# A change to a kernel

A Trainium2 kernel in raw Bass. Each change is traced through the code before it is run; then its result is given, and at the end why.

## The inputs

The reference program's inputs, by name, type and shape:

~~~text
x: float32 [32, 56, 128]
ctx_1024: float32 [32, 1500, 128]
mask_BxSxS2_bk1: bool [32, 56, 1500]
g_xattn: float32 [2]
g_ffn: float32 [2]
L0_xattn_Wq: float32 [128, 128]
L0_xattn_Wk: float32 [128, 128]
L0_xattn_Wv: float32 [128, 128]
L0_xattn_Wp: float32 [128, 128]
L0_xattn_bp: float32 [128]
L0_xattn_lq1: float32 [4]
L0_xattn_lk1: float32 [4]
L0_xattn_lq2: float32 [4]
L0_xattn_lk2: float32 [4]
L0_xattn_subln_w: float32 [8]
L0_ffn_router_w: float32 [8, 128]
L0_ffn_router_b: float32 [8]
L0_ffn_w_up: float32 [8, 256, 128]
L0_ffn_w_down: float32 [8, 128, 256]
L0_ffn_shared_w_up: float32 [1, 256, 128]
L0_ffn_shared_w_down: float32 [1, 128, 256]
L1_xattn_Wq: float32 [128, 128]
L1_xattn_bq: float32 [128]
L1_xattn_Wk: float32 [128, 128]
L1_xattn_bk: float32 [128]
L1_xattn_Wv: float32 [128, 128]
L1_xattn_bv: float32 [128]
L1_xattn_Wo: float32 [128, 128]
L1_xattn_bo: float32 [128]
L1_ffn_w12: float32 [8, 512, 128]
L1_ffn_w3: float32 [8, 128, 256]
L1_ffn_gate_w: float32 [8, 128]
~~~

## The kernel

This version passes the check below. Parts that the changes do not touch are left out, as marked.

~~~python
import math
from contextlib import ExitStack
import numpy as np
import concourse.bass as bass
from concourse import mybir
F32 = mybir.dt.float32
F16 = mybir.dt.float16
U8 = mybir.dt.uint8
ALU = mybir.AluOpType
ACT = mybir.ActivationFunctionType
AX = mybir.AxisListType
B, SQ, D, SK = 32, 56, 128, 1500
TOKENS = B * SQ
TT = 2 * SQ
NTT = TOKENS // TT
CH = 4
NCH = NTT // CH
CW = CH * TT
VH, VD = 16, 8
KT = 125
NKT = SK // KT
THIRD = 4
NTHIRD = NKT // THIRD
TK = THIRD * KT
NE = 8
FF = 256
EPS = 1e-5
# ... lines 28 to 31 left out
SLOTS = 3
# ... lines 33 to 35 left out
        self.heads, self.hd = heads, hd
        self.group_dims = group_dims
        self.groups = D // group_dims
        self.group_heads = group_dims // hd
        self.group_cols = self.group_heads * SQ
        self.masked = masked
# ... lines 42 to 48 left out
        self.pieces = self.pair_tiles * NTHIRD
        self.o_cols = self.cols // 4
        self.uses_f = 2
L0 = Layer("L0", 32, 4, 32, False)
L1 = Layer("L1", 16, 8, 16, True)
def at_least(eng, sem, value):
    if isinstance(value, int) and value <= 0:
        return
    eng.wait_ge(sem, value)
def build(nc, a, out):
    ctx = ExitStack()
    with ctx:
        def sb(name, shape, dt=F32):
            return ctx.enter_context(nc.sbuf_tensor(name, shape, dt))
        def sem(name):
            return ctx.enter_context(nc.semaphore(name))
        score_ps = [ctx.enter_context(nc.psum_tensor(f"score_ps{i}", [128, 2, 512], F32)) for i in range(2)]
        max_ps = [ctx.enter_context(nc.psum_tensor(f"max_ps{i}", [128, 512], F32)) for i in range(2)]
        acc_ps = ctx.enter_context(nc.psum_tensor("acc_ps", [128, 512], F32))
        spare_ps = ctx.enter_context(nc.psum_tensor("spare_ps", [128, 512], F32))
        bank = [score_ps[0][:, 0, :], score_ps[0][:, 1, :], score_ps[1][:, 0, :], score_ps[1][:, 1, :],
                max_ps[0][:, :], max_ps[1][:, :], acc_ps[:, :], spare_ps[:, :]]
        X = sb("X", [TT, NTT, D])
# ... lines 72 to 74 left out
        neg_half = sb("neg_half", [128, 64])
        tg = sb("tg", [128, 4])
        lam = sb("lam", [SQ, 16])
        keep = sb("keep", [TT, NTT])
        small = {n: sb(n, s) for n, s in (
# ... lines 80 to 86 stand in the diff
        qstack = [sb(f"qstack{i}", [128, L0.cols], F16) for i in range(SLOTS)]
        vext = [sb(f"vext{i}", [KT, NKT, VH // 2, 32]) for i in range(SLOTS)]
        probs = [sb(f"probs{i}", [KT, 2 * 896]) for i in range(2)]
        ctx_in = sb("ctx_in", [KT, NKT, D])
        ctxT = sb("ctxT", [128, SK])
# ... lines 92 to 105 stand in the diff
        rms = sb("rms", [SQ, 2, VH])
        attn_n = sb("attn_n", [SQ, VH, VD])
        s_in = sem("inputs_loaded")
        s_set = sem("vector_setup")
        s_tanh = sem("tanh_done")
# ... lines 111 to 127 left out
        with nc.Block() as block:
# ... lines 129 to 142 left out
            def _(dve):
# ... lines 144 to 153 left out
                for i in range(2):
                    link(nc.vector.tensor_scalar(small[f"WpT{i}"][:, :], small[f"WpT{i}"][:, :], tg[:, i:i + 1], None, ALU.mult))
                    link(nc.vector.tensor_scalar(small[f"bp{i}"][:, :], small[f"bp{i}"][:, :], tg[0:TT, i:i + 1], None, ALU.mult))
                    link(nc.vector.tensor_scalar(small[f"WkT{i}"][:, :], small[f"WkT{i}"][:, :], QK_UP, None, ALU.mult))
                link(nc.vector.tensor_scalar(small["bk1"][:, :], small["bk1"][:, :], QK_UP, None, ALU.mult))
            @block.scalar
            def _(act):
# ... lines 161 to 171 stand in the diff
        project(T, 0)
        normalise(T, "norm0f", None)
        feed_forward(T, 0)
        normalise(T, "norm1", 1)
        attend(T, L1)
# ... lines 177 to 185 left out
def apart(eng):
    eng.nop(nofuse=True)
def chain(eng, s):
    count = [0]
    def link(instruction):
        count[0] += 1
        instruction.then_inc(s, 1)
        eng.wait_ge(s, count[0])
# ... lines 194 to 202 left out
def normalise(T, tag, layer):
    nc, a, sem, bank = T["nc"], T["a"], T["sem"], T["bank"]
    X, XnT, ident, small = T["X"], T["XnT"], T["ident"], T["small"]
# ... lines 206 to 211 left out
    s_xn = sem(tag + "_normalised")
    s_xt = sem(tag + "_transposed")
    s_xnt = sem(tag + "_xnt_ready")
    s_qn = sem(tag + "_queries_projected")
    s_qs = sem(tag + "_queries_scaled")
# ... lines 217 to 233 stand in the diff
            def wide(v):
                return v.unsqueeze(2).to_broadcast([TT, CH, D])
            def first(c):
                x = X[:, CH * c:CH * c + CH, :]
                s = [st[:, k, CH * c:CH * c + CH] for k in range(6)]
# ... lines 239 to 256 left out
            if layer == 1:
# ... lines 258 to 261 left out
                for c in range(NCH):
                    dve.wait_ge(s_qn, c + 1)
                    dst = xn[:, CH * c:CH * c + CH, :]
                    ps = bank[4 + c][0:TT, :].rearrange("p (t d) -> p t d", t=CH)
                    bq = small["bq1"][:, :].unsqueeze(1).to_broadcast([TT, CH, D])
                    link(nc.vector.tensor_tensor(dst, ps, bq, ALU.add))
                    nc.vector.tensor_tensor(dst, dst, wide(keep[:, CH * c:CH * c + CH]), ALU.mult).then_inc(s_qs, 1)
# ... lines 269 to 275 stand in the diff
                pool.wait_ge(s_var, c + 1)
                nc.gpsimd.tensor_tensor(st[:, 4, CH * c:CH * c + CH], st[:, 3, CH * c:CH * c + CH],
                                        T["neg_half"][0:TT, 0:CH], ALU.pow).then_inc(s_rstd, 1)
        @block.tensor
        def _(pe):
            for c in range(NCH):
                pe.wait_ge(s_xn, c + 1)
                for t in range(CH):
                    last = nc.tensor.transpose(bank[c][:, TT * t:TT * t + TT], xn[:, CH * c + t, :], ident[0:TT, 0:TT])
# ... lines 285 to 287 left out
            for c in range(NCH):
                pe.wait_ge(s_xnt, c + 1)
                for t in range(CH):
                    last = nc.tensor.matmul(bank[4 + c][0:TT, D * t:D * t + D],
# ... lines 292 to 294 left out
            for c in range(NCH):
                pe.wait_ge(s_qs, c + 1)
                for t in range(CH):
                    last = nc.tensor.transpose(bank[c][:, TT * t:TT * t + TT], xn[:, CH * c + t, :], ident[0:TT, 0:TT])
                last.then_inc(s_qt, 1)
        @block.scalar
        def _(act):
# ... lines 302 to 306 left out
            if layer == 0:
                for c in range(NCH):
                    act.wait_ge(s_qn, c + 1)
                    nc.scalar.activation(xn[:, CH * c:CH * c + CH, :].rearrange("p t d -> p (t d)"), bank[4 + c][0:TT, :],
                                         ACT.Copy, scale=head_scale).then_inc(s_qs, 1)
            for c in range(NCH):
                act.wait_ge(s_qt, c + 1)
                nc.scalar.activation(T["qh"][:, CW * c:CW * c + CW], bank[c][:, 0:CW], ACT.Copy).then_inc(s_qh, 1)
def attend(T, L):
# ... lines 316 to 324 stand in the diff
    qstack = [T["qstack"][i][:, 0:L.cols].rearrange("p (g c) -> p g c", g=NG) for i in range(SLOTS)]
    Wk, Wv = small[f"WkT{layer}"], small[f"WvT{layer}"]
    R = L.rows
    S = heads_sets = L.heads // VH
    s_const = sem(L.name + "_constant_rows")
    s_ctx = sem(L.name + "_context_loaded")
# ... lines 331 to 345 stand in the diff
    s_av = sem(L.name + "_weighted_values_done")
    s_piece = sem(L.name + "_max_scores_ready")
    s_red = sem(L.name + "_max_reduced")
    s_neg = sem(L.name + "_negative_max_ready")
# ... lines 350 to 367 stand in the diff
        return sorted(uses, key=lambda u: where[u])
    FULL = len(spare_uses(True, True, True))
    PROLOGUE = 2 * len(prep) + 1
    FIRST = PROLOGUE + len(prep) + 1
    LOOPS = (B - 5) // SLOTS
    class At:
        def __init__(self, j, c):
            self.j, self.c = j, c
            self.n = j * SLOTS + c
            self.slot = c % SLOTS
            self.turn = j + c // SLOTS
        def plus(self, d):
            return At(self.j, self.c + d)
    def iterations(eng, body, prologue=None, epilogue=None):
        if prologue:
            prologue()
        body(At(0, 0), PROLOGUE, spare_uses(False, True, True), False, True, True)
        with eng.Fori(0, LOOPS) as j:
            for c in range(1, 1 + SLOTS):
                at = At(j, c)
                body(at, (at.n - 1) * FULL + FIRST, spare_uses(True, True, True), True, True, True)
        before = FIRST + SLOTS * LOOPS * FULL
        for n in range(SLOTS * LOOPS + 1, B):
            has_m, has_p = n + 1 < B, n + 2 < B
            uses = spare_uses(True, has_m, has_p)
            body(At(0, n), before, uses, True, has_m, has_p)
            before += len(uses)
        if epilogue:
            epilogue(before)
    def copied_out(at, kind, i):
        p = at.plus(2)
        return {"T": (s_ctxT, NTHIRD * p.n + i + 1), "K": (s_kl, NTHIRD * p.n + i + 1),
                "V": (s_v, NTHIRD * p.n + i + 1), "M": (s_mr, at.n + 2),
# ... lines 401 to 411 stand in the diff
            for i in range(SLOTS):
                for g in range(NG):
                    sp.dma_start(kstack[i][R - 2:R, g, :], a["ones_rows"]).then_inc(s_const, 16)
                if L.masked:
                    for g in range(NG):
                        sp.dma_start(qstack[i][3 * GD:3 * GD + SQ, g, :], a["big_ident"]).then_inc(s_const, 16)
            sp.wait_ge(s_const, CONST)
            def load(at):
                sp.dma_start(ctx_in[:, :, :],
                             a["ctx"][bass.ds(at.n, 1), :, :].rearrange("b (p t) d -> (b p) t d", t=NKT)).then_inc(s_ctx, 16)
# ... lines 422 to 445 stand in the diff
                    row = L.score_rows + part
                    sp.dma_start(T["qstack"][at.slot][row:row + 1, 0:L.cols],
# ... lines 448 to 457 stand in the diff
                if has_p:
# ... lines 459 to 484 stand in the diff
                        pool.wait_ge(s_ks[prev.slot], K_INC * (prev.turn + 1))
                    apart(pool)
# ... lines 487 to 502 stand in the diff
            def use(at, kind, i, before):
                if before:
                    pe.wait_ge(*copied_out(*before))
                p = at.plus(2)
                if kind == "T":
                    if i == 0:
                        pe.wait_ge(s_ctx, 16 * (p.n + 1))
                    for t in range(THIRD):
                        last = nc.tensor.transpose(spare_ps[:, KT * t:KT * t + KT], ctx_in[:, THIRD * i + t, :], ident[0:KT, 0:KT])
# ... lines 512 to 515 left out
                if kind == "V":
                    for t in range(THIRD):
                        k = TK * i + KT * t
                        last = nc.tensor.matmul(spare_ps[0:KT, D * t:D * t + D], ctxT[:, k:k + KT], Wv[:, :], start=True, stop=True)
# ... lines 520 to 523 left out
                if kind == "F":
                    pe.wait_ge(s_os, at.n)
                    apart(pe)
                    for b in range(2 * S):
                        k = (i * 2 * S + b) * SQ
                        last = nc.tensor.transpose(spare_ps[0:SQ, 128 * b:128 * b + 128], out_sb[:, k:k + SQ], ident[:, :])
                    last.then_inc(s_ready, 1)
                if kind == "A":
                    pe.wait_ge(s_attn, at.n)
                    apart(pe)
                    nc.tensor.transpose(spare_ps[:, 0:SQ], attn_n[:, :, :].rearrange("q h d -> q (h d)"), ident[0:SQ, 0:SQ]).then_inc(s_ready, 1)
            def search(at, p):
                u, third = p // NTHIRD, p % NTHIRD
# ... lines 537 to 543 stand in the diff
                                 start=True, stop=True).then_inc(s_piece, 1)
            def scores(at, t, h):
                number = (at.n * NKT + t) * H + h
                at_least(pe, s_exp, number - 1)
                if t == 0 and h == 0:
                    pe.wait_ge(s_mrow[at.slot], M_INC * (at.turn + 1))
                buf = score_ps[number_parity(t, h)]
                for k in range(L.half_groups):
                    g = h * L.half_groups + k
                    per_bank = L.half_groups // 2
                    o = (k % per_bank) * GC
                    last = nc.tensor.matmul(buf[0:KT, k // per_bank, o:o + GC], kstack[at.slot][0:R, g, KT * t:KT * t + KT],
                                            qstack[at.slot][0:R, g, :], start=True, stop=True)
# ... lines 557 to 576 stand in the diff
                    for kind, i in prep:
                        use(At(0, n - 2), kind, i, before)
                        before = (At(0, n - 2), kind, i)
# ... lines 580 to 585 stand in the diff
                    nonlocal before
# ... lines 587 to 609 stand in the diff
                    before = (At(0, B), kind, i)
            iterations(pe, body, prologue, epilogue)
        @block.scalar
# ... lines 613 to 619 stand in the diff
                    nc.scalar.activation(ctxT[:, TK * i:TK * i + TK], spare_ps[:, 0:TK], ACT.Copy).then_inc(s_ctxT, 1)
                if kind == "K":
                    if i == 0 and not (isinstance(p.n, int) and p.n == 0):
                        prev = p.plus(-1)
                        act.wait_ge(s_ks[prev.slot], K_INC * (prev.turn + 1))
                    if L is L0:
                        nc.scalar.activation(khl[:, 0, TK * i:TK * i + TK], spare_ps[:, 0:TK], ACT.Copy).then_inc(s_kh, 1)
                    else:
                        nc.scalar.activation(khl[:, 0, TK * i:TK * i + TK], spare_ps[:, 0:TK], ACT.Identity,
                                             bias=small["bk1"][:, :]).then_inc(s_kh, 1)
                if kind == "V":
# ... lines 631 to 636 stand in the diff
                number = (at.n * NKT + t) * H + h
                act.wait_ge(s_scores, number + 1)
                if h == 0:
                    at_least(act, s_av, at.n * NKT + t - 1)
                nc.scalar.activation(probs[t % 2][:, 896 * h:896 * h + 896].rearrange("k (b c) -> k b c", b=2),
                                     score_ps[(t * H + h) % 2][0:KT, :, 0:448], ACT.Exp, scale=EXP_SCALE).then_inc(s_exp, 1)
# ... lines 643 to 645 left out
            def prologue():
# ... lines 647 to 651 left out
            def body(at, base, uses, has_f, has_m, has_p):
                for t in range(NKT):
# ... lines 654 to 659 left out
                    for kind, i, number in at_step(uses, base, t, 1):
                        drain(at, kind, i, number)
            def epilogue(before):
                copy_output(B)
# ... lines 664 to 676 stand in the diff
                    p = at.plus(2)
                    dve.wait_ge(s_kh, NTHIRD * p.n + i + 1)
                    if L is L0:
                        nc.vector.tensor_tensor(khl[:, 1, TK * i:TK * i + TK], spare_ps[:, 0:TK],
                                                khl[:, 0, TK * i:TK * i + TK], ALU.subtract).then_inc(s_kl, 1)
                    else:
                        nc.vector.scalar_tensor_tensor(khl[:, 1, TK * i:TK * i + TK], spare_ps[:, 0:TK], small["bk1"][:, :],
                                                       khl[:, 0, TK * i:TK * i + TK], ALU.add, ALU.subtract).then_inc(s_kl, 1)
                if kind == "M":
                    m = at.plus(1)
                    high, low = max_rows[0:L.pair_tiles, 0, :], max_rows[0:L.pair_tiles, 1, :]
                    nc.vector.tensor_scalar(high, spare_ps[0:L.pair_tiles, 0:TT], 1.0 / BIG, None, ALU.mult).then_inc(s_high, 1)
# ... lines 689 to 733 stand in the diff
                                     AX.X).then_inc(s_red, 1)
                if p == L.pieces - 1:
                    dve.wait_ge(s_red, (at.n + 1) * L.pieces)
                    nc.vector.tensor_reduce(neg_max[:, 0:L.pair_tiles], max_part[:, 0:L.pair_tiles, :], AX.X, ALU.max,
                                            negate=True).then_inc(s_neg, 1)
            def prologue():
                number = 0
                for n in range(2):
                    for kind, i in prep:
                        drain(At(0, n - 2), kind, i, number)
                        number += 1
# ... lines 745 to 768 stand in the diff
    s_x = sem(f"p{layer}_bias_added")
    with nc.Block() as block:
        @block.tensor
        def _(pe):
            for c in range(NCH):
                for t in range(CH):
                    k = CW * c + TT * t
                    last = nc.tensor.matmul(bank[c][0:TT, D * t:D * t + D], T["attnT"][:, k:k + TT], small[f"WpT{layer}"][:, :],
# ... lines 777 to 788 left out
def feed_forward(T, layer):
    nc, a, sem, bank, X, XnT, small = T["nc"], T["a"], T["sem"], T["bank"], T["X"], T["XnT"], T["small"]
# ... lines 791 to 794 left out
    UB = 2 if gated else 3
    DB = 2 if gated else 3
# ... lines 797 to 817 left out
    row = T["probs"][1][0:TT, :]
# ... lines 819 to 957 left out
def kernel(**inputs):
# ... lines 959 to 961 left out
    arrays = {
# ... lines 963 to 968 left out
        "lk2": x["L0_xattn_lk2"], "routerT0": x["L0_ffn_router_w"].T, "router_b": x["L0_ffn_router_b"],
        "routerT1": x["L1_ffn_gate_w"].T,
        "wup0": np.concatenate([x["L0_ffn_w_up"], x["L0_ffn_shared_w_up"]]).transpose(2, 0, 1),
        "wdn0": np.concatenate([x["L0_ffn_w_down"], x["L0_ffn_shared_w_down"]]).reshape(NE + 1, D, FF // 128, 128).transpose(3, 0, 2, 1),
# ... lines 973 to 980 stand in the diff
    }
    nc = bacc.Bacc("TRN2", target_bir_lowering=False, num_devices=1)
    feeds, aps = {}, {}
    for name, array in arrays.items():
# ... lines 985 to 991 left out
~~~

## The check

Each version is built for the chip and then run in the instruction-level simulator with its race detector on. The run must end, and the outputs must be finite and agree with the reference within bounds. A version can fail by a data race, a semaphore race, a deadlock, NaN or inf, wrong values, a read of memory that it has not written, or a refusal by the build. The simulator fills memory that was never written with NaN and refuses most reads of bytes that still belong to an earlier tile.

## Change 1, to the kernel above

~~~diff
--- before.py
+++ after.py
@@ -80,7 +80,7 @@
             ("WqT0", [128, D]), ("WkT0", [128, D]), ("WvT0", [128, D]), ("WpT0", [128, D]),
             ("WqT1", [128, D]), ("WkT1", [128, D]), ("WvT1", [128, D]), ("WpT1", [128, D]),
             ("bp0", [TT, D]), ("bp1", [TT, D]), ("bq1", [TT, D]), ("bv1", [SQ, D]), ("bk1", [128, 1]),
-            ("subln", [128, 1]), ("headsel0", [128, L0.group_heads]), ("headsel1", [128, L1.group_heads]),
+            ("subln", [128, 1]), ("headsel0", [3 * L0.group_dims, L0.group_heads]), ("headsel1", [3 * L1.group_dims, L1.group_heads]),
             ("routerT0", [128, NE]), ("routerT1", [128, NE]), ("router_b", [TT, NE]), ("desc", [TT, NE]))}
         ks_words = L1.groups * SK
         kstack = [sb(f"kstack{i}", [128, ks_words], F16) for i in range(SLOTS)]
@@ -92,14 +92,15 @@
         khl = sb("khl", [128, 2, SK], F16)
         qh = sb("qh", [128, TOKENS], F16)
         ql = sb("ql", [128, TOKENS], F16)
-        qblock = [sb(f"qblock{i}", [128, L0.group_cols], F16) for i in range(2)]
+        qrows = sb("qrows", [128, L1.groups, SQ], F16)
         mask_in = sb("mask_in", [SQ, SK], U8)
         mask_big = sb("mask_big", [SQ, SK], F16)
         out_sb = sb("out_sb", [128, L0.o_cols])
         max_part = sb("max_part", [TT, 16, NTHIRD])
         neg_max = sb("neg_max", [TT, 16])
         max_rows = sb("max_rows", [16, 2, TT], F16)
-        rden = sb("rden", [SQ, 2, 2, 4])
+        turned = sb("turned", [SQ, 2, 512])
+        rden = sb("rden", [SQ, 2, 4, 4])
         heads_out = sb("heads_out", [SQ, 2, VH, VD])
         attn = sb("attn", [SQ, VH, VD])
         attn_sq = sb("attn_sq", [SQ, VH, VD])
@@ -161,11 +162,13 @@
                 act.wait_ge(s_tanh, 1)
                 nc.scalar.activation(lam_s[:, 2:4], lam_s[:, 0:2], ACT.Exp).then_inc(s_tanh, 1)
                 nc.scalar.activation(tg[:, :], tg[:, :], ACT.Tanh).then_inc(s_tanh, 1)
-        T = dict(nc=nc, a=a, sem=sem, bank=bank, score_ps=score_ps, max_ps=max_ps, acc_ps=acc_ps, spare_ps=spare_ps,
+        q_dram = nc.dram_tensor("q_parts", (2, D, TOKENS), F16).ap()
+        k_dram = nc.dram_tensor("k_parts", (2, D, SK), F16).ap()
+        T = dict(nc=nc, a=a, q_dram=q_dram, k_dram=k_dram, sem=sem, bank=bank, score_ps=score_ps, max_ps=max_ps, acc_ps=acc_ps, spare_ps=spare_ps,
                  X=X, XnT=XnT, attnT=attnT, ident=ident, neg_half=neg_half, tg=tg, small=small, kstack=kstack,
                  qstack=qstack, vext=vext, probs=probs, ctx_in=ctx_in, ctxT=ctxT, khl=khl, qh=qh, ql=ql,
-                 qblock=qblock, mask_in=mask_in, mask_big=mask_big, out_sb=out_sb, max_part=max_part,
-                 neg_max=neg_max, max_rows=max_rows, rden=rden, heads_out=heads_out, attn=attn, attn_sq=attn_sq,
+                 qrows=qrows, mask_in=mask_in, mask_big=mask_big, out_sb=out_sb, max_part=max_part,
+                 neg_max=neg_max, max_rows=max_rows, turned=turned, rden=rden, heads_out=heads_out, attn=attn, attn_sq=attn_sq,
                  rms=rms, attn_n=attn_n, neg_lam=lam_s[:, 5:6], keep=keep, sb=sb, ctx=ctx)
         normalise(T, "norm0", 0)
         attend(T, L0)
@@ -217,17 +220,25 @@
     s_qt = sem(tag + "_queries_transposed")
     s_qh = sem(tag + "_query_high_ready")
     s_mask = sem(tag + "_mask_loaded")
+    s_ql = sem(tag + "_query_low_ready")
+    s_qd = sem(tag + "_queries_stored")
     head_scale = QK_UP * (L0.hd, L1.hd)[layer or 0] ** -0.5
     mask_row = T["kstack"][0][0:TT, :].bitcast(U8)
     MT = 4
     with nc.Block() as block:
-        if layer == 1:
+        if layer is not None:
             @block.sync
             def _(sp):
-                src = a["mask"].rearrange("(t p) k -> p t k", p=TT)
-                for c in range(NTT // MT):
-                    sp.dma_start(mask_row[:, c * MT * SK:(c + 1) * MT * SK].rearrange("p (t k) -> p t k", t=MT)
-                                 if c < 4 else None, src[:, MT * c:MT * c + MT, :]).then_inc(s_mask, 16)
+                if layer == 1:
+                    src = a["mask"].rearrange("(t p) k -> p t k", p=TT)
+                    for c in range(NTT // MT):
+                        sp.dma_start(mask_row[:, c * MT * SK:(c + 1) * MT * SK].rearrange("p (t k) -> p t k", t=MT),
+                                     src[:, MT * c:MT * c + MT, :]).then_inc(s_mask, 16)
+                sp.wait_ge(s_qh, NCH)
+                sp.dma_start(T["q_dram"][0, :, :], T["qh"][:, :]).then_inc(s_qd, 16)
+                sp.wait_ge(s_ql, NCH)
+                sp.dma_start(T["q_dram"][1, :, :], T["ql"][:, :]).then_inc(s_qd, 16)
+                sp.wait_ge(s_qd, 32)
         @block.vector
         def _(dve):
             link = chain(dve, sem(tag + "_chain"))
@@ -269,7 +280,7 @@
             for c in range(NCH):
                 dve.wait_ge(s_qh, c + 1)
                 nc.vector.tensor_tensor(T["ql"][:, CW * c:CW * c + CW], bank[c][:, 0:CW],
-                                        T["qh"][:, CW * c:CW * c + CW], ALU.subtract)
+                                        T["qh"][:, CW * c:CW * c + CW], ALU.subtract).then_inc(s_ql, 1)
         @block.gpsimd
         def _(pool):
             for c in range(NCH):
@@ -316,9 +327,9 @@
     nc, a, sem, ident, small = T["nc"], T["a"], T["sem"], T["ident"], T["small"]
     score_ps, max_ps, acc_ps, spare_ps = T["score_ps"], T["max_ps"], T["acc_ps"], T["spare_ps"]
     probs, ctx_in, ctxT, khl, vext = T["probs"], T["ctx_in"], T["ctxT"], T["khl"], T["vext"]
-    qblock, mask_in, mask_big, out_sb = T["qblock"], T["mask_in"], T["mask_big"], T["out_sb"]
+    qrows, mask_in, mask_big, out_sb = T["qrows"], T["mask_in"], T["mask_big"], T["out_sb"]
     max_part, neg_max, max_rows = T["max_part"], T["neg_max"], T["max_rows"]
-    rden, heads_out, attn, attn_sq, rms, attn_n = (T[k] for k in ("rden", "heads_out", "attn", "attn_sq", "rms", "attn_n"))
+    turned, rden, heads_out, attn, attn_sq, rms, attn_n = (T[k] for k in ("turned", "rden", "heads_out", "attn", "attn_sq", "rms", "attn_n"))
     layer = 0 if L is L0 else 1
     GD, NG, GC, H = L.group_dims, L.groups, L.group_cols, L.halves
     kstack = [T["kstack"][i][:, 0:NG * SK].rearrange("p (g k) -> p g k", g=NG) for i in range(SLOTS)]
@@ -331,15 +342,17 @@
     s_mask = sem(L.name + "_mask_loaded")
     s_big = sem(L.name + "_mask_scaled")
     s_ks = [sem(f"{L.name}_kstack_filled{i}") for i in range(SLOTS)]
-    s_qs = [sem(f"{L.name}_qstack_filled{i}") for i in range(SLOTS)]
+    s_qr = sem(L.name + "_query_rows_loaded")
+    s_kd = sem(L.name + "_keys_stored")
     s_mrow = [sem(f"{L.name}_maximum_rows_filled{i}") for i in range(SLOTS)]
     s_ctxT = sem(L.name + "_ctxT_ready")
     s_kh = sem(L.name + "_key_high_ready")
     s_kl = sem(L.name + "_key_low_ready")
     s_v = sem(L.name + "_values_ready")
-    s_qb = sem(L.name + "_qblock_ready")
+    s_qs = sem(L.name + "_qstack_ready")
     s_ready = sem(L.name + "_spare_filled")
-    s_turned = sem(L.name + "_heads_normalised")
+    s_turned = sem(L.name + "_turned_output_ready")
+    s_rden = sem(L.name + "_reciprocals_ready")
     s_at = sem(L.name + "_attnT_ready")
     s_scores = sem(L.name + "_scores_ready")
     s_exp = sem(L.name + "_probs_ready")
@@ -350,18 +363,18 @@
     s_mr = sem(L.name + "_max_split")
     s_os = sem(L.name + "_output_copied")
     s_attn = sem(L.name + "_attention_normalised")
-    s_ms = sem(L.name + "_mean_square_ready")
-    s_rs = sem(L.name + "_rms_ready")
     CONST = 16 * SLOTS * NG * (2 if L.masked else 1)
-    K_INC = 16 * (3 * NG + (NG if L.masked else 0))
-    Q_INC = 16 * 3 * NG
+    K_INC = 16 * (3 + 1 if L.masked else 3 * NG)
+    Q_INC = 16 * 3
     M_INC = 32
     LAST = NKT - 1
     prep = [("T", 0), ("K", 0), ("T", 1), ("K", 1), ("T", 2), ("K", 2), ("V", 0), ("V", 1), ("V", 2)]
-    where = {("T", 0): (0, 0), ("K", 0): (0, 1), ("T", 1): (1, 0), ("K", 1): (1, 1), ("T", 2): (2, 0), ("K", 2): (2, 1),
-             ("F", 0): (3, 0), ("F", 1): (3, 1), ("V", 0): (4, 0), ("V", 1): (4, 1), ("V", 2): (5, 0), ("A", 0): (5, 1),
-             ("M", 0): (10 if H == 2 else 9, 0)}
-    per_step = 5 if H == 2 else 3
+    where = {("T", 0): (0, 0), ("K", 0): (1, 0), ("F", 0): (1, 1), ("T", 1): (2, 0), ("F", 1): (2, 1), ("K", 1): (3, 0),
+             ("T", 2): (4, 0), ("K", 2): (5, 0), ("V", 0): (6, 0), ("V", 1): (7, 0), ("V", 2): (8, 0), ("A", 0): (9, 0),
+             ("M", 0): (9, 1)}
+    per_step = L.pieces // NKT
+    AHEAD = 3
+    early = AHEAD * per_step
     turnaround = [("F", i) for i in range(L.uses_f)] + [("A", 0)]
     def spare_uses(has_f, has_m, has_p):
         uses = (prep if has_p else []) + (turnaround if has_f else []) + ([("M", 0)] if has_m else [])
@@ -401,11 +414,11 @@
                 "F": (s_turned, (at.n - 1) * L.uses_f + i + 1), "A": (s_at, at.n)}[kind]
     def at_step(uses, base, t, side):
         return [(kind, i, base + k) for k, (kind, i) in enumerate(uses) if where[kind, i] == (t, side)]
-    def pieces_of(t, part):
-        first = min(t * per_step, L.pieces)
-        last = min((t + 1) * per_step, L.pieces)
-        cut = min(first + (2 if H == 2 else 1), last)
-        return range(first, cut) if part == 0 else range(cut, last)
+    def searched(at, t, k):
+        if k >= per_step:
+            return []
+        d, p = (1, early + t * per_step + k) if t < NKT - AHEAD else (2, (t - NKT + AHEAD) * per_step + k)
+        return [] if isinstance(at.n, int) and at.n + d >= B else [(at.plus(d), p)]
     with nc.Block() as block:
         @block.sync
         def _(sp):
@@ -422,24 +435,29 @@
                 if L.masked:
                     at_least(sp, s_big, at.n)
                     sp.dma_start(mask_in[:, :], a["mask"][bass.ds(at.n * SQ, SQ), :]).then_inc(s_mask, 16)
-            def fill_q(at):
-                sp.wait_ge(s_qb, at.n + 1)
+            def load_q(at):
+                at_least(sp, s_qs, at.n)
                 apart(sp)
-                at_least(sp, s_scores, (at.n - 2) * NKT * H)
-                for g in range(NG):
-                    for row, part in ((0, 0), (GD, 1), (2 * GD, 0)):
-                        sp.dma_start(qstack[at.slot][row:row + GD, g, :],
-                                     qblock[part][GD * g:GD * g + GD, 0:GC]).then_inc(s_qs[at.slot], 16)
+                for row, part in ((0, 0), (GD, 1), (2 * GD, 0)):
+                    sp.dma_start(qrows[row:row + GD, 0:NG, :],
+                                 T["q_dram"][part, :, bass.ds(at.n * SQ, SQ)].rearrange("(g r) q -> r g q", g=NG)).then_inc(s_qr, 16)
             def fill_k(at):
                 sp.wait_ge(s_kl, NTHIRD * (at.n + 1))
-                for g in range(NG):
+                if L.masked:
+                    apart(sp)
+                    sp.dma_start(T["k_dram"].rearrange("a p k -> p a k"), khl[:, :, :]).then_inc(s_kd, 16)
+                    sp.wait_ge(s_kd, 16 * (at.n + 1))
+                    for row, part in ((0, 0), (GD, 0), (2 * GD, 1)):
+                        sp.dma_start(kstack[at.slot][row:row + GD, :, :],
+                                     T["k_dram"][part, :, :].rearrange("(g r) k -> r g k", g=NG)).then_inc(s_ks[at.slot], 16)
+                for g in range(0 if L.masked else NG):
                     for row, part in ((0, 0), (GD, 0), (2 * GD, 1)):
                         sp.dma_start(kstack[at.slot][row:row + GD, g, :],
                                      khl[GD * g:GD * g + GD, part, :]).then_inc(s_ks[at.slot], 16)
                 if L.masked:
                     sp.wait_ge(s_big, at.n + 1)
-                    for g in range(NG):
-                        sp.dma_start(kstack[at.slot][3 * GD:3 * GD + SQ, g, :], mask_big[:, :]).then_inc(s_ks[at.slot], 16)
+                    sp.dma_start(kstack[at.slot][3 * GD:3 * GD + SQ, :, :],
+                                 mask_big[:, :].unsqueeze(1).to_broadcast([SQ, NG, SK])).then_inc(s_ks[at.slot], 16)
             def fill_m(at):
                 sp.wait_ge(s_mr, at.n + 1)
                 for part in range(2):
@@ -448,10 +466,11 @@
                                  max_rows[0:L.pair_tiles, part, :]).then_inc(s_mrow[at.slot], 16)
             def prologue():
                 load(At(0, 0))
+                load_q(At(0, 0))
                 for n in range(2):
                     sp.wait_ge(s_ctxT, NTHIRD * (n + 1))
                     load(At(0, n + 1))
-                    fill_q(At(0, n))
+                    load_q(At(0, n + 1))
                     fill_k(At(0, n))
                 fill_m(At(0, 0))
             def body(at, base, uses, has_f, has_m, has_p):
@@ -459,26 +478,28 @@
                     sp.wait_ge(s_ctxT, NTHIRD * (at.n + 3))
                     if not (isinstance(at.n, int) and at.n + 3 >= B):
                         load(at.plus(3))
-                    fill_q(at.plus(2))
                     fill_k(at.plus(2))
+                    if not (isinstance(at.n, int) and at.n + 3 >= B):
+                        load_q(at.plus(3))
                 if has_m:
                     fill_m(at.plus(1))
             iterations(sp, body, prologue)
+        s_chain = sem(L.name + "_normalisation_chain")
+        s_high = sem(L.name + "_max_high_ready")
+        LINKS = 2 * S + (8 if L is L0 else 0)
+        def turned_view(x, h):
+            return turned[:, :, 0:256 * S].rearrange("q i (s a j e) -> q i s a j e", s=S, a=2, j=4)[:, :, x, h, :, :]
         @block.gpsimd
         def _(pool):
             sel = small[f"headsel{layer}"]
             def prepare(at):
                 prev = at.plus(-1)
-                if not (isinstance(at.n, int) and at.n == 0):
-                    pool.wait_ge(s_qs[prev.slot], Q_INC * (prev.turn + 1))
-                apart(pool)
-                for part, src in enumerate((T["qh"], T["ql"])):
-                    q = src[:, bass.ds(at.n * SQ, SQ)]
-                    last = nc.gpsimd.tensor_tensor(
-                        qblock[part][:, 0:GC].rearrange("p (h q) -> p h q", q=SQ),
-                        q.unsqueeze(1).to_broadcast([128, L.group_heads, SQ]),
-                        sel[:, :].unsqueeze(2).to_broadcast([128, L.group_heads, SQ]), ALU.mult)
-                last.then_inc(s_qb, 1)
+                pool.wait_ge(s_qr, Q_INC * (at.n + 1))
+                at_least(pool, s_scores, (at.n - 2) * NKT * H)
+                nc.gpsimd.tensor_tensor(
+                    qstack[at.slot][0:3 * GD, :, :].rearrange("r g (h q) -> r g h q", q=SQ),
+                    qrows[0:3 * GD, 0:NG, :].unsqueeze(2).to_broadcast([3 * GD, NG, L.group_heads, SQ]),
+                    sel[:, :].unsqueeze(1).unsqueeze(3).to_broadcast([3 * GD, NG, L.group_heads, SQ]), ALU.mult).then_inc(s_qs, 1)
                 if L.masked:
                     pool.wait_ge(s_mask, 16 * (at.n + 1))
                     if not (isinstance(at.n, int) and at.n == 0):
@@ -487,16 +508,41 @@
                     nc.gpsimd.tensor_scalar(mask_big[:, :].rearrange("q (t p) -> q t p", t=NKT),
                                             mask_in[:, :].rearrange("q (p t) -> q t p", t=NKT),
                                             -BIG, None, ALU.mult).then_inc(s_big, 1)
-            def rms_power(n):
+            def finish(n):
+                count = [0]
+                def link(instruction):
+                    count[0] += 1
+                    instruction.then_inc(s_chain, 1)
+                    pool.wait_ge(s_chain, (n - 1) * LINKS + count[0])
+                pool.wait_ge(s_rden, n * 2)
+                for h in range(2):
+                    for x in range(S):
+                        ins = nc.gpsimd.tensor_tensor(
+                            heads_out[:, x, :, :].rearrange("q (i j a) d -> q i j a d", i=2, a=2)[:, :, :, h, :],
+                            turned_view(x, h)[:, :, :, 16 * h:16 * h + VD],
+                            rden[:, h, :, :].rearrange("q (i s) j -> q i s j", i=2)[:, :, x, :].unsqueeze(3).to_broadcast([SQ, 2, 4, VD]),
+                            ALU.mult)
+                        link(ins)
                 if L is L0:
-                    pool.wait_ge(s_ms, n)
-                    nc.gpsimd.tensor_tensor(rms[:, 1, :], rms[:, 0, :], T["neg_half"][0:SQ, 0:VH], ALU.pow).then_inc(s_rs, 1)
+                    link(nc.gpsimd.tensor_scalar(attn[:, :, :], heads_out[:, 1, :, :], T["neg_lam"], None, ALU.mult))
+                    link(nc.gpsimd.tensor_tensor(attn[:, :, :], attn[:, :, :], heads_out[:, 0, :, :], ALU.add))
+                    link(nc.gpsimd.tensor_tensor(attn_sq[:, :, :], attn[:, :, :], attn[:, :, :], ALU.mult))
+                    for w in (4, 2, 1):
+                        link(nc.gpsimd.tensor_tensor(attn_sq[:, :, 0:w], attn_sq[:, :, 0:w], attn_sq[:, :, w:2 * w], ALU.add))
+                    link(nc.gpsimd.tensor_scalar(rms[:, 0, :], attn_sq[:, :, 0], 1.0 / VD, EPS, ALU.mult, ALU.add))
+                    link(nc.gpsimd.tensor_tensor(rms[:, 1, :], rms[:, 0, :], T["neg_half"][0:SQ, 0:VH], ALU.pow))
+                    nc.gpsimd.tensor_tensor(attn_n[:, :, :], attn[:, :, :], rms[:, 1, :].unsqueeze(2).to_broadcast([SQ, VH, VD]),
+                                            ALU.mult).then_inc(s_attn, 1)
+                else:
+                    nc.gpsimd.tensor_tensor(attn_n[:, :, :].rearrange("q h d -> q (h d)"),
+                                            heads_out[:, 0, :, :].rearrange("q h d -> q (h d)"),
+                                            small["bv1"][:, :], ALU.add).then_inc(s_attn, 1)
             def body(at, base, uses, has_f, has_m, has_p):
                 if has_p:
                     prepare(at.plus(2))
                 if has_f:
-                    rms_power(at.n)
-            iterations(pool, body, lambda: (prepare(At(0, 0)), prepare(At(0, 1))), lambda before: rms_power(B))
+                    finish(at.n)
+            iterations(pool, body, lambda: (prepare(At(0, 0)), prepare(At(0, 1))), lambda before: finish(B))
         @block.tensor
         def _(pe):
             pe.wait_ge(s_const, CONST)
@@ -537,7 +583,7 @@
                 g = u * TT // GC
                 if p == 0:
                     pe.wait_ge(s_ks[at.slot], K_INC * (at.turn + 1))
-                    pe.wait_ge(s_qs[at.slot], Q_INC * (at.turn + 1))
+                    pe.wait_ge(s_qs, at.n + 1)
                 at_least(pe, s_red, at.n * L.pieces + p - 1)
                 nc.tensor.matmul(max_ps[p % 2][0:TT, 0:TK], T["qstack"][at.slot][0:L.score_rows, TT * u:TT * u + TT],
                                  kstack[at.slot][0:L.score_rows, g, TK * third:TK * third + TK],
@@ -557,20 +603,21 @@
                 last.then_inc(s_scores, 1)
             def number_parity(t, h):
                 return (t * H + h) % 2
-            def weigh(at, t):
-                pe.wait_ge(s_exp, (at.n * NKT + t + 1) * H)
-                if t == 0:
-                    at_least(pe, s_os, at.n)
-                    pe.wait_ge(s_v, NTHIRD * (at.n + 1))
-                for i in range(2):
-                    for j in range(4):
-                        u = 4 * i + j
-                        moving = probs[t % 2][:, 0:S * 896].rearrange("k (s c) -> k s c", s=S)[:, :, TT * u:TT * u + TT]
-                        last = nc.tensor.matmul(
-                            acc_ps[32 * j:32 * j + 32, TT * S * i:TT * S * (i + 1)].rearrange("p (s c) -> p s c", s=S),
-                            vext[at.slot][:, t, u, :], moving, start=(t == 0 and i == 0), stop=(t == LAST),
-                            skip_group_check=True)
-                last.then_inc(s_av, 1)
+            def weigh(at, t, i):
+                if i == 0:
+                    pe.wait_ge(s_exp, (at.n * NKT + t + 1) * H)
+                    if t == 0:
+                        at_least(pe, s_os, at.n)
+                        pe.wait_ge(s_v, NTHIRD * (at.n + 1))
+                for j in range(4):
+                    u = 4 * i + j
+                    moving = probs[t % 2][:, 0:S * 896].rearrange("k (s c) -> k s c", s=S)[:, :, TT * u:TT * u + TT]
+                    last = nc.tensor.matmul(
+                        acc_ps[32 * j:32 * j + 32, TT * S * i:TT * S * (i + 1)].rearrange("p (s c) -> p s c", s=S),
+                        vext[at.slot][:, t, u, :], moving, start=(t == 0 and i == 0), stop=(t == LAST),
+                        skip_group_check=True)
+                if i == 1:
+                    last.then_inc(s_av, 1)
             def prologue():
                 before = None
                 for n in range(2):
@@ -580,6 +627,8 @@
                 for p in range(L.pieces):
                     search(At(0, 0), p)
                 use(At(0, -1), "M", 0, before)
+                for p in range(early):
+                    search(At(0, 1), p)
             def body(at, base, uses, has_f, has_m, has_p):
                 before = (at.plus(-1), "M", 0)
                 def step_uses(t, side):
@@ -587,23 +636,25 @@
                     for kind, i, _ in at_step(uses, base, t, side):
                         use(at, kind, i, before)
                         before = (at, kind, i)
+                def step_search(t, k):
+                    for ahead, p in searched(at, t, k):
+                        search(ahead, p)
                 for t in range(NKT):
                     step_uses(t, 0)
                     for h in range(H):
                         scores(at, t, h)
-                        if h == 0 and has_m:
-                            for p in pieces_of(t, 0):
-                                search(at.plus(1), p)
-                    if t:
-                        weigh(at, t - 1)
-                    elif has_f:
-                        weigh(at.plus(-1), LAST)
-                    if has_m:
-                        for p in pieces_of(t, 1):
-                            search(at.plus(1), p)
-                    step_uses(t, 1)
+                        step_search(t, h)
+                    for i in range(2):
+                        if t:
+                            weigh(at, t - 1, i)
+                        elif has_f:
+                            weigh(at.plus(-1), LAST, i)
+                        if i == 0:
+                            step_uses(t, 1)
+                        step_search(t, H + i)
             def epilogue(base):
-                weigh(At(0, B - 1), LAST)
+                for i in range(2):
+                    weigh(At(0, B - 1), LAST, i)
                 before = (At(0, B - 1), "A", 0)
                 for kind, i in turnaround:
                     use(At(0, B), kind, i, before)
@@ -613,7 +664,7 @@
         def _(act):
             def drain(at, kind, i, number):
                 p = at.plus(2)
-                if kind in "MF":
+                if kind == "M":
                     return
                 act.wait_ge(s_ready, number + 1)
                 if kind == "T":
@@ -631,6 +682,10 @@
                     nc.scalar.activation(
                         vext[p.slot][:, THIRD * i:THIRD * i + THIRD, :, :].rearrange("k t u (a e) -> k t (u a) e", a=2)[:, :, :, 0:VD],
                         spare_ps[0:KT, :].rearrange("k (t h d) -> k t h d", t=THIRD, d=VD), ACT.Copy).then_inc(s_v, 1)
+                if kind == "F":
+                    if i == 0 and not (isinstance(at.n, int) and at.n == 1):
+                        act.wait_ge(s_attn, at.n - 1)
+                    nc.scalar.activation(turned[:, i, 0:256 * S], spare_ps[0:SQ, 0:256 * S], ACT.Copy).then_inc(s_turned, 1)
                 if kind == "A":
                     nc.scalar.activation(T["attnT"][:, bass.ds((at.n - 1) * SQ, SQ)], spare_ps[:, 0:SQ], ACT.Copy).then_inc(s_at, 1)
             def exps(at, t, h):
@@ -664,13 +719,10 @@
                 for k, (kind, i) in enumerate(turnaround):
                     drain(At(0, B), kind, i, before + k)
             iterations(act, body, prologue, epilogue)
-        s_chain = sem(L.name + "_normalisation_chain")
-        s_high = sem(L.name + "_max_high_ready")
-        LINKS = L.uses_f * 3 + (3 if L is L0 else 0)
         @block.vector
         def _(dve):
             def drain(at, kind, i, number):
-                if kind in "TVA":
+                if kind in "TVAF":
                     return
                 dve.wait_ge(s_ready, number + 1)
                 if kind == "K":
@@ -689,45 +741,12 @@
                     dve.wait_ge(s_high, m.n + 1)
                     nc.vector.scalar_tensor_tensor(low, high, -BIG, spare_ps[0:L.pair_tiles, 0:TT],
                                                    ALU.mult, ALU.add).then_inc(s_mr, 1)
-                if kind == "F":
-                    link = linked(at)
-                    turned = spare_ps[0:SQ, 0:256 * S].rearrange("q (s a j e) -> q s a j e", s=S, a=2, j=4)
-                    for h in range(2):
-                        link(nc.vector.reciprocal(rden[:, h, 0:S, :], turned[:, :, h, :, 16 * h + VD]))
-                    for h in range(2):
-                        last = nc.vector.tensor_tensor(
-                            heads_out[:, 0:S, :, :].rearrange("q s (i j a) d -> q s i j a d", i=2, a=2)[:, :, i, :, h, :],
-                            turned[:, :, h, :, 16 * h:16 * h + VD],
-                            rden[:, h, 0:S, :].unsqueeze(3).to_broadcast([SQ, S, 4, VD]), ALU.mult)
-                        if h == 0:
-                            link(last)
-                    last.then_inc(s_turned, 1)
-                    if i == L.uses_f - 1:
-                        dve.wait_ge(s_turned, at.n * L.uses_f)
-                        if L is L0:
-                            link(nc.vector.scalar_tensor_tensor(attn[:, :, :], heads_out[:, 1, :, :], T["neg_lam"],
-                                                                heads_out[:, 0, :, :], ALU.mult, ALU.add))
-                            link(nc.vector.tensor_tensor(attn_sq[:, :, :], attn[:, :, :], attn[:, :, :], ALU.mult))
-                            link(nc.vector.reduce_sum(rms[:, 0, :], attn_sq[:, :, :], AX.X))
-                            nc.vector.tensor_scalar(rms[:, 0, :], rms[:, 0, :], 1.0 / VD, EPS, ALU.mult, ALU.add).then_inc(s_ms, 1)
-            links = {}
-            def linked(at):
-                if links.get("at") is not at:
-                    links.update(at=at, count=0)
-                def link(instruction):
-                    links["count"] += 1
-                    instruction.then_inc(s_chain, 1)
-                    dve.wait_ge(s_chain, (at.n - 1) * LINKS + links["count"])
-                return link
-            def finish(at):
-                if L is L0:
-                    dve.wait_ge(s_rs, at.n)
-                    nc.vector.tensor_tensor(attn_n[:, :, :], attn[:, :, :], rms[:, 1, :].unsqueeze(2).to_broadcast([SQ, VH, VD]),
-                                            ALU.mult).then_inc(s_attn, 1)
-                else:
-                    nc.vector.tensor_tensor(attn_n[:, :, :].rearrange("q h d -> q (h d)"),
-                                            heads_out[:, 0, :, :].rearrange("q h d -> q (h d)"),
-                                            small["bv1"][:, :], ALU.add).then_inc(s_attn, 1)
+            def reciprocals(n):
+                dve.wait_ge(s_turned, n * L.uses_f)
+                for h in range(2):
+                    t5 = turned[:, :, 0:256 * S].rearrange("q i (s a j e) -> q i s a j e", s=S, a=2, j=4)
+                    nc.vector.reciprocal(rden[:, h, 0:2 * S, :].rearrange("q (i s) j -> q i s j", i=2),
+                                         t5[:, :, :, h, :, 16 * h + VD]).then_inc(s_rden, 1)
             def reduce_piece(at, p):
                 dve.wait_ge(s_piece, at.n * L.pieces + p + 1)
                 nc.vector.reduce_max(max_part[:, p // NTHIRD, p % NTHIRD:p % NTHIRD + 1], max_ps[p % 2][0:TT, 0:TK],
@@ -745,24 +764,21 @@
                 for p in range(L.pieces):
                     reduce_piece(At(0, 0), p)
                 drain(At(0, -1), "M", 0, number)
+                for p in range(early):
+                    reduce_piece(At(0, 1), p)
             def body(at, base, uses, has_f, has_m, has_p):
                 for t in range(NKT):
                     for kind, i, number in at_step(uses, base, t, 0):
                         drain(at, kind, i, number)
-                    if has_m:
-                        for p in (*pieces_of(t, 0), *pieces_of(t, 1)):
-                            reduce_piece(at.plus(1), p)
-                    if t == where["A", 0][0] and has_f:
-                        finish(at)
-                    for kind, i, number in at_step(uses, base, t, 1):
-                        drain(at, kind, i, number)
-            def epilogue(before):
-                for k, (kind, i) in enumerate(turnaround):
-                    if kind == "A":
-                        finish(At(0, B))
-                    drain(last_at, kind, i, before + k)
-            last_at = At(0, B)
-            iterations(dve, body, prologue, epilogue)
+                    for k in range(H + 2):
+                        if k == H:
+                            for kind, i, number in at_step(uses, base, t, 1):
+                                drain(at, kind, i, number)
+                            if t == where["F", 1][0] + 1 and has_f:
+                                reciprocals(at.n)
+                        for ahead, p in searched(at, t, k):
+                            reduce_piece(ahead, p)
+            iterations(dve, body, prologue, lambda before: reciprocals(B))
 def project(T, layer):
     nc, sem, bank, X, small = T["nc"], T["sem"], T["bank"], T["X"], T["small"]
     s_ps = sem(f"p{layer}_projected")
@@ -973,8 +989,8 @@
         "wup1": x["L1_ffn_w12"].transpose(2, 0, 1),
         "wdn1": x["L1_ffn_w3"].reshape(NE, D, FF // 128, 128).transpose(3, 0, 2, 1),
         "ident": np.eye(128, dtype=np.float32),
-        "headsel0": (np.arange(D)[:, None] // L0.hd % L0.group_heads == np.arange(L0.group_heads)).astype(np.float32),
-        "headsel1": (np.arange(D)[:, None] // L1.hd % L1.group_heads == np.arange(L1.group_heads)).astype(np.float32),
+        **{f"headsel{i}": np.tile(np.arange(L.group_dims)[:, None] // L.hd == np.arange(L.group_heads), (3, 1)).astype(np.float32)
+           for i, L in enumerate((L0, L1))},
         "ones_rows": np.repeat(np.array([[BIG], [1.0]], np.float16), SK, axis=1),
         "big_ident": np.tile(np.eye(SQ) * BIG, L1.group_heads).astype(np.float16),
         "desc": np.arange(NE, 0, -1).astype(np.float32),
~~~

### Trace

1. Hunks in order.
 - `headsel0/1` shrink to `3 * group_dims` rows (96 and 48).
 - `qblock` goes; `qrows` [128, 8, 56] F16 and `turned` [56, 2, 512] come; `rden` grows to [56, 2, 4, 4].
 - `q_dram` and `k_dram` are added and entered in T.
 - `normalise` stores qh and ql to DRAM (`s_ql`, `s_qd`).
 - `attend`: `s_qs` becomes one semaphore; `s_qr`, `s_kd`, `s_rden` are new; `K_INC`, `Q_INC`, `where`, `per_step`, `AHEAD` change; `searched` replaces `pieces_of`.
 - SP: `load_q` and `fill_k` are rewritten. Pool: `prepare` builds qstack, `finish` normalises. PE: `weigh` is split by i and search runs three steps ahead. ACT drains F. DVE keeps K, M, `reciprocals` and the pieces.
 - Host `headsel` arrays are tiled by 3.

2. Constants. L0: 32 heads, GD 32, NG 4, GC 448, H 2, S 2, 48 pieces, `per_step` 4, `early` 12. L1: 16 heads, GD 16, NG 8, GC 112, H 1, S 1, 24 pieces, `per_step` 2, `early` 6. `16 * (3 + 1 if L.masked else 3 * NG)` parses as 16*4 = 64 masked and 16*12 = 192 otherwise; `fill_k` issues 3+1 and 12 DMAs. These agree. The tiled `headsel` is [96, 8] and [48, 2], as declared.

3. Query DRAM path. SP waits `s_qh` NCH, stores, waits `s_ql` NCH, stores, then waits `s_qd` 32, the full total, before its part of the block ends. `q_dram` is read in attend's later block. In attend, `load_q(n)` waits `s_qs` n, so Pool has finished reading qrows for n-1 and has seen all 48*n of `s_qr`. No two generations share `s_qr` in flight. Closed.

4. Does qstack get overwritten too early? `prepare(n+2)` writes the slot of n-1 after `at_least(pool, s_scores, (at.n - 2) * NKT * H)`, which is every score through n-1. Rows 0:96 (L0) and 0:48 (L1) leave the maximum rows and mask identity alone. PE waits `s_qs, at.n + 1` at p == 0. Closed.

5. The removed `fill_q` also held the `s_scores` wait in front of `fill_k`. Is kstack now unguarded? `fill_k(n+2)` waits `s_kl` 3(n+3), whose last K use sits at step 5 of body n on PE. `scores(n, 4, H-1)` before it waited for `s_exp` past every exponential of n-1, hence past every score of n-1. The chain s_exp, PE, s_ready, ACT/DVE, `s_kl`, SP orders the write.

6. `k_dram`: store n+1 follows `s_kl`, behind ACT's `act.wait_ge(s_ks[prev.slot], ...)`, so the loads of n have landed. `s_kd` is waited in full before the loads are issued. The Trainium skill says a DMA that reads what another wrote needs exactly that completion wait. Closed.

7. Deadlock trial, masked prologue: `load(0)`, `load_q(0)`; Pool `prepare(0)` gives s_qs 1, s_big 1; SP `load(1)`, `load_q(1)`, `fill_k(0)`; `prepare(1)` gives s_qs 2, waits s_ks[0], then s_big 2; SP `load(2)`, `load_q(2)`, `fill_k(1)`. Body 0: `prepare(2)` has s_qr 144 and s_mask 48 to come; SP `fill_k(2)` precedes `load_q(3)`. Search (2, 0) at t = 9 needs K2 from t = 5. No cycle.

8. `searched`: L0 t=0 gives pieces 12..15 of n+1, t=8 gives 44..47, t=9 gives 0..3 of n+2, t=11 gives 8..11. L1 t=8 gives 22, 23; k=2 is empty. M at (9,1) follows piece 47. PE and DVE use the same order.

9. Is `max_part` reused early? At t=9, k=0 DVE writes `max_part[:, 0, 0:1]` for n+2, after the `neg_max` reduction that read it at t=8. PE's search waits `s_red`, not `s_neg`, so only DVE order separates the two. The Trainium skill calls VectorE a strict FIFO and describes a flush after each op, with stale data measured for a read after a write. It also says an op that is not held starts earlier. Here the read comes first and the write second, so the values should hold; a detector report stays possible.

10. F and ACT. PE's F0 at (1,1) waits `s_os` n. `copy_output` lies in omitted lines, but `exps` at t=2 waits `s_av` for `weigh(n, 0)`, which itself waits `s_os`; the copy therefore precedes t=2 and stands before the side-1 drain in the loop. `turned` is rewritten only after `s_attn` n-1, and `reciprocals` at t=3 waits `s_turned` 2n. The spare bank passes on through `s_turned`. Closed.

11. Pool `finish` links: L0 has 4 products plus 1+1+1+3+1+1 = 8, total 12 = 2*2+8; L1 has 2. `LINKS` agrees. Operands are all SBUF with at most three free dimensions.

12. Do writer and reader of `rden` agree on its index? Writer: `rden[:, h, 0:2 * S, :].rearrange("q (i s) j -> q i s j", i=2)`. Reader: `rden[:, h, :, :].rearrange("q (i s) j -> q i s j", i=2)[:, :, x, :]`. L0, S=2: both split 4 into i=2, s=2; index 2i+s on each side. L1, S=1: the writer splits 2 entries, so index i, that is 0 and 1. The reader still splits all 4, so s=2, and x=0 picks 2i, that is 0 and 2.

13. Consequence in L1: for i=1 the product uses `rden[:, h, 2, :]`. L1 never writes it; its last writer is L0's `reciprocals(B)`, entry i=1, s=0. It is initialised and finite, and ordered by earlier waits and the end of L0's block. Heads 8..15 (i=1) of every L1 batch are scaled by reciprocals of L0's last batch instead of their own sums. The right values sit unread at index 1. Nothing later repairs this: `attn_n` takes `heads_out[:, 0]` plus `bv1`, and A sends it to `attnT`.

14. Remaining: the mask broadcast DMA repeats only its source, and `weigh` still clears each accumulator quadrant once at t=0, i=0. Both close.

15. Ranking: the `rden` mismatch is certain on every schedule and corrupts half of L1's heads with finite numbers. The `max_part` reuse is met earlier but is only a possible report. The forecast is a run that ends finite with values off the reference.

Verdict before the run: it gives wrong values (chance of passing: 4 in 100).

### Result

The version failed with a data race.

~~~text
RaceCondition: Single-core race (core 0)
WRITE(max_part) without proper synchronization with prior op READ(max_part) which is DVE instruction #154, but this WRITE is only synchronized with DVE instructions through #153.
Prior Instruction I-5627 : DVE TensorReduce wait:S[L0_max_reduced]>=96 out=[dt.float32@neg_max_set:[[16, 112], [1, 16]]] in=[dt.float32@max_part_set:[[48, 112], [3, 16], [1, 3]]] op=AluOpType.max axis=AxisListType.X negate=True  update:S[L0_negative_max_ready]++1
Current Instruction I-5629 : DVE TensorReduce wait:S[L0_max_scores_ready]>=97 out=[dt.float32@max_part_set:[[48, 112], [1, 1]]] in=[dt.float32@max_ps0_set:[[512, 112], [1, 500]]] op=AluOpType.max axis=AxisListType.X  update:S[L0_max_reduced]++1
~~~

## Trying a fix

Step 9: I-5627 reads `max_part` at `s_red` 96 (`at.n` 1); I-5629 writes at `s_piece` 97 (`at.n` 2, piece 0). Piece 0 must wait for `s_neg`, once per batch, since DVE order does not satisfy the check. Steps 12 and 13: the `rden` reader needs the writer's bounds.

~~~diff
--- before.py
+++ after.py
@@ -521,5 +521,5 @@
                             heads_out[:, x, :, :].rearrange("q (i j a) d -> q i j a d", i=2, a=2)[:, :, :, h, :],
                             turned_view(x, h)[:, :, :, 16 * h:16 * h + VD],
-                            rden[:, h, :, :].rearrange("q (i s) j -> q i s j", i=2)[:, :, x, :].unsqueeze(3).to_broadcast([SQ, 2, 4, VD]),
+                            rden[:, h, 0:2 * S, :].rearrange("q (i s) j -> q i s j", i=2)[:, :, x, :].unsqueeze(3).to_broadcast([SQ, 2, 4, VD]),
                             ALU.mult)
                         link(ins)
@@ -749,4 +749,6 @@
                                          t5[:, :, :, h, :, 16 * h + VD]).then_inc(s_rden, 1)
             def reduce_piece(at, p):
+                if p == 0:
+                    at_least(dve, s_neg, at.n)
                 dve.wait_ge(s_piece, at.n * L.pieces + p + 1)
                 nc.vector.reduce_max(max_part[:, p // NTHIRD, p % NTHIRD:p % NTHIRD + 1], max_ps[p % 2][0:TT, 0:TK],
~~~

`s_neg` rises once per batch, so `at.n` counts exactly the reductions that read `max_part` before batch `at.n` writes it. They stand earlier in the DVE stream, so no cycle arises. With `0:2 * S`, L1 reads entries 0 and 1 as written, and L0 is unchanged. The race stopped the run in body 0, before any output was normalised; the Pool chain and the left-out placement of `copy_output` are the remaining risk. Chance of passing: 77 in 100.

The patched version passed the check.

The patched version passed, which bears out that `s_neg` supplies the missing order. It was not run on a chip. The patch cures the fault for the check. It gives up only the freedom of piece 0's reduction to start before the `neg_max` reduction completes; the search ahead stays. By the code, a wait on `s_neg` in PE's `search` at `p == 0` would also do; it was not run. No run tested the `rden` hunk alone, so its need rests on the code.

## Why change 1 failed

The deciding rule comes from the message: on one engine too, here DVE, a write needs a semaphore path from the earlier read, or an explicit drain between the two. Before the change the M drain stood between the `neg_max` reduction and the next batch's pieces; its `s_ready` wait likely carried `s_neg` through PE (that line is left out).

The Trainium skill calls VectorE a strict FIFO, and the stale data that it measures there is for a read after a write; here a write follows a read.

On a chip. Only the checker objects to this; by the code and the pages no harm to the result on a chip follows (not run).

The trace in hindsight. Step 9 found the exact pair and its place, then let it go: "the values should hold; a detector report stays possible". It answered whether a chip's values survive, while the check includes a race detector. The missing wait is the same on every schedule, so step 15's "only a possible report" was wrong, and with it the ranking below a fault met later, in L1, and the forecast of a run that ends.

The printed code hinted at the rule: DVE waits on its own increments, as in `dve.wait_ge(s_red, (at.n + 1) * L.pieces)` before the `neg_max` reduction and in `chain` after each instruction. M at (9, 1) is drained on DVE at `k == H`, in L0 after two pieces of n + 2, so comparing it with k = 0 would have shown that the old separation was lost.

Steps 12 and 13 recount correctly. The L1 `rden` mismatch is a second fault by the code, though the failing run stopped before it. The patched version slices `0:2 * S` on the reader too, so it lacks that mismatch.

To carry over. When a change starts the next iteration's writes to a single buffer earlier, check that a semaphore wait still reaches the previous iteration's last reader, on the same engine too. On DVE, queue order alone does not satisfy this race detector.
